# A change to a kernel

A Trainium2 kernel in raw Bass. Each change is traced through the code before it is run; then its result is given, and at the end why.

## The inputs

From the reference program:

~~~python
kernel_name = 'mk_gnn_ffn_d1_gnn_r8_d13a0a'
~~~

The reference program's inputs, by name, type and shape:

~~~text
x: float32 [6250, 256]
src: int32 [206250]
dst: int32 [206250]
edge_type_8: int32 [206250]
node_type_5: int32 [6250]
L0_gnn_basis0: float32 [4, 256, 256]
L0_gnn_comp0: float32 [8, 4]
L0_gnn_root0: float32 [256, 256]
L0_gnn_bias0: float32 [256]
L0_gnn_basis1: float32 [4, 256, 256]
L0_gnn_comp1: float32 [8, 4]
L0_gnn_root1: float32 [256, 256]
L0_gnn_bias1: float32 [256]
L0_gnn_lin_w: float32 [5, 256, 256]
L0_gnn_lin_b: float32 [5, 256]
L0_ffn_gamma: float32 [256]
L0_ffn_beta: float32 [256]
L0_ffn_Wr: float32 [256, 8]
L0_ffn_br: float32 [8]
L0_ffn_W1: float32 [8, 256, 512]
L0_ffn_b1: float32 [8, 512]
L0_ffn_W2: float32 [8, 512, 256]
L0_ffn_b2: float32 [8, 256]
~~~

## The kernel

This version passes the check below. Parts that the changes do not touch are left out, as marked.

~~~python
from contextlib import ExitStack
import math
import concourse.bass as bass
from concourse import mybir
ALU = mybir.AluOpType
ACT = mybir.ActivationFunctionType
AX = mybir.AxisListType
F32 = mybir.dt.float32
BF16 = mybir.dt.bfloat16
I32 = mybir.dt.int32
U32 = mybir.dt.uint32
P = 128
N, D, E, R, NBASIS, TYPES = 6250, 256, 206250, 8, 4, 5
EXPERTS, HID = 8, 512
EPS = 1e-5
HALVES = D // P
# ... lines 17 to 19 left out
BLOCKS = -(-N // BD)
PAIRS = -(-N // P)
# ... lines 22 to 25 left out
RUN = 3
TILES = 18
CAP = TILES * P
EROWS, ECOLS = 125, E // 125
# ... lines 30 to 32 left out
GROUP = 7
GROUPS = PAIRS // GROUP
PARTS = 3
# ... lines 36 to 50 left out
HOT_MAX = R * max(hi - lo for lo, hi in WIN)
class Chain:
    def __init__(self, eng, sem):
        self.eng, self.sem, self.base, self.n = eng, sem, 0, 0
    def begin(self, base):
        self.base, self.n = base, 0
    def link(self, ins):
        self.n += 1
        ins.then_inc(self.sem, 1)
        self.eng.wait_ge(self.sem, self.base + self.n)
def build(nc, x, src, dst, etype, ntype, basis0, comp0, root0, bias0, basis1, comp1, root1, bias1,
          lin_w, lin_b, gamma, beta, Wr, br, W1, b1, W2, b2, out):
    with ExitStack() as ctx:
        def sb(name, shape, dt):
            return ctx.enter_context(nc.sbuf_tensor(name, shape, dt))
        def sem(name):
            return ctx.enter_context(nc.semaphore(name))
# ... lines 68 to 71 left out
        table = [dram("table0", (NPAD, PARTS * D), BF16), dram("table1", (NPAD, PARTS * D), BF16)]
        idx_d = dram("idx_d", (P, BLOCKS, TILES), I32)
        rel_d = dram("rel_d", (P, BLOCKS, TILES), F32)
        inv_d = dram("inv_d", (BLOCKS, SLOTS), F32)
# ... lines 76 to 85 stand in the diff
        linw_sb = sb("linw_sb", [P, TYPES, HALVES, D], F32)
        root_sb = sb("root_sb", [P, HALVES, D], F32)
        wr_sb = sb("wr_sb", [P, HALVES, EXPERTS], F32)
# ... lines 89 to 92 left out
        comp_sb = [small[:, 40:72], sb("comp1_sb", [P, R * NBASIS], F32)[:, :]]
        linb_sb = sb("linb_sb", [TYPES, D], F32)
        b2_sb = sb("b2_sb", [EXPERTS, D], F32)
        br_sb = sb("br_sb", [1, EXPERTS], F32)
# ... lines 97 to 100 left out
        iota8 = sb("iota8", [P, EXPERTS], F32)
        pid = sb("pid", [P, 1], F32)
        hot = sb("hot", [P, 2, HOT_AT[TILES]], BF16)
        idx = sb("idx", [P, 2, TILES], I32)
        rel = sb("rel", [P, 2, TILES], F32)
        inv = sb("inv", [P, 2, SLOTS], F32)
        hcur = sb("hcur", [P, HALVES, P], F32)
        parts = sb("parts", [P, PARTS, D], BF16)
        rest = sb("rest", [P, D], F32)
        xcur = sb("xcur", [P, D], F32)
# ... lines 111 to 121 left out
        xnT = sb("xnT", [P, HALVES, P], F32)
        lg = sb("lg", [P, EXPERTS], F32)
# ... lines 124 to 126 left out
        soft = sb("soft", [P, 4], F32)
        wfull = sb("wfull", [P, 2, EXPERTS], F32)
        wfT = sb("wfT", [EXPERTS, P], F32)
        act = sb("act", [P, 2, HCH, P], F32)
        o = sb("o", [P, D], F32)
        def carve(t, at, n):
            return t[:, at:at + n]
        GW = GROUP * D
        xg = [carve(ffn_w, i * GW, GW).rearrange("p (t d) -> p t d", t=GROUP) for i in range(2)]
        xn = [carve(ffn_w, (2 + i) * GW, GW).rearrange("p (t d) -> p t d", t=GROUP) for i in range(2)]
        grest = carve(ffn_w, 4 * GW, GW).rearrange("p (t d) -> p t d", t=GROUP)
        gparts = [carve(ffn_w, 5 * GW + i * PARTS * GW // 2, PARTS * GW // 2).bitcast(BF16).rearrange(
# ... lines 139 to 143 left out
        grstd = sb("grstd", [P, 2, GROUP], F32)
        gshift = sb("gshift", [P, 2, GROUP], F32)
# ... lines 146 to 153 stand in the diff
        rel_all = hot[:, :, :].rearrange("p a c -> p (a c)").bitcast(F32)[:, 0:BLOCKS * TILES].rearrange(
            "p (b t) -> p b t", t=TILES)
# ... lines 156 to 158 left out
        limit_row = x1[:, 0:BLOCKS]
        before = x1[:, P:P + BLOCKS]
# ... lines 161 to 166 left out
        g_rows = carve(early, 3 * MW, PARTS * D // 2).bitcast(BF16)
# ... lines 168 to 177 left out
        in_window = xg[0].rearrange("p t d -> p (t d)")[:, 0:BLOCKS * TILES].rearrange("p (b t) -> p b t", t=TILES)
        general_i = sb("general_i", [1, 1], I32)
        bank = [ctx.enter_context(nc.psum_tensor(f"bank{i}", [P, 512], F32)) for i in range(8)]
        S = bank[0:2]
        T, T2, C = bank[2], bank[3], bank[4]
# ... lines 183 to 187 left out
        basis_in = [sem(f"basis_in{i}") for i in range(2)]
        ffn_in = sem("ffn_in")
        edges_f = sem("edges_f")
        edges_out = sem("edges_out")
# ... lines 192 to 202 left out
        s_general = sem("s_general")
        tables_out = sem("tables_out")
# ... lines 205 to 211 stand in the diff
        g_var = sem("g_var")
        g_std = sem("g_std")
        ln_var = sem("ln_var")
        ln_std = sem("ln_std")
        margin_done = sem("margin_done")
        tanh_done = sem("tanh_done")
        g_hi = sem("g_hi")
        g_rest = sem("g_rest")
        g_mid = sem("g_mid")
        g_lo = sem("g_lo")
        g_T = sem("g_T")
        g_Tc = sem("g_Tc")
        g_out = [sem(f"g_out{i}") for i in range(2)]
        idx_in = [sem(f"idx_in{i}") for i in range(2)]
        gathered = [sem(f"gathered{k}") for k in range(TILES)]
        used = {k: sem(f"used{k}") for k in range(RUN - 1, TILES, RUN)}
        hot_ready = sem("hot_ready")
        sc_ready = sem("sc_ready")
        tr_done = sem("tr_done")
# ... lines 231 to 275 left out
        def summed(eng, G, h, back=0):
            eng.wait_ge(used[TILES - 1], G * 2 + (START + h + 1 - back))
# ... lines 278 to 281 left out
        x_g = x[0:(GROUPS - 1) * GROUP * P, :].rearrange("(g t p) d -> g p t d", t=GROUP, p=P)
# ... lines 283 to 286 left out
        def _(sp):
            for q in (relu_done, rest_done, o_done, mid_done, lo_done, znT_done, lin_acc, *used.values()):
                sp.sem_inc(q, START)
            for i, a in enumerate((dst, etype, src)):
                sp.dma_start(raw[:, i, :], a.rearrange("(p c) -> p c", p=EROWS)).then_inc(raw_in[i], 16)
            def load_group(i, g):
                if not isinstance(g, int) or g >= 2:
                    sp.wait_ge(g_norm, g - 1)
                if isinstance(g, int) and g == GROUPS - 1:
# ... lines 296 to 299 left out
                else:
                    src_ap = x_g[g] if isinstance(g, int) else x_g[bass.ds(g, 1), :, :, :].rearrange(
                        "a p t d -> (a p) t d")
                    sp.dma_start(xg[i], src_ap).then_inc(xg_in[i], 16)
            load_group(0, 0)
# ... lines 305 to 311 stand in the diff
            sp.dma_start(root_sb[:, :, :], root0.rearrange("(k p) e -> p k e", p=P)).then_inc(weights_in, 16)
            for v, a in ((bias_sb[0], bias0), (bias_sb[1], bias1), (gamma_sb, gamma), (beta_sb, beta)):
                with nc.allow_non_contiguous_dma(reason="256 values once"):
                    sp.dma_start(v, a.rearrange("(k p) -> p k", p=P)).then_inc(weights_in, 16)
            for v, a in zip(comp_sb, (comp0, comp1)):
                sp.dma_start(v, a.rearrange("r b -> (r b)").partition_broadcast(P)).then_inc(weights_in, 16)
            with nc.allow_non_contiguous_dma(reason="4096 values once"):
                sp.dma_start(b1_sb.rearrange("p (e c) -> p e c", e=EXPERTS),
                             b1.rearrange("e (c p) -> p e c", p=P)).then_inc(weights_in, 16)
            sp.dma_start(linb_sb[:, :], lin_b).then_inc(weights_in, 16)
# ... lines 322 to 328 stand in the diff
                sp.wait_ge(g_lo, g + 1)
                dst_ap = tab_g[g] if isinstance(g, int) else tab_g[bass.ds(g, 1), :, :, :].rearrange(
                    "a p t d -> (a p) t d")
                sp.dma_start(dst_ap, gparts[i].rearrange("p t q d -> p t (q d)")).then_inc(g_out[i], 16)
            with sp.Fori(0, (GROUPS - 1) // 2 - 1) as g2:
                for i in range(2):
                    store_group(i, g2 * 2 + i)
                    load_group(i, g2 * 2 + i + 2)
            store_group(0, GROUPS - 3)
            load_group(0, GROUPS - 1)
            store_group(1, GROUPS - 2)
            store_group(0, GROUPS - 1)
# ... lines 341 to 345 left out
            def plain():
                sp.sem_inc(sp_waited, 1)
            def load_edges(h, G, p):
                summed(sp, G, h, back=2)
                plain()
# ... lines 351 to 373 left out
            def store_inv(p):
                sp.wait_ge(sc_ready, p * 2 + 2)
                sp.dma_start(inv_p[bass.ds(p, 1), :, :], inv[0:1, :, :]).then_inc(inv_out, 16)
            with sp.If(general):
                for i in range(2):
                    sp.wait_ge(g_out[i], 16 * (4 - i))
# ... lines 380 to 382 left out
            with sp.Fori(1, PAIRS) as p:
# ... lines 384 to 387 left out
            for i in range(2):
                sp.wait_ge(g_out[i], 16 * (4 - i))
            sp.wait_ge(g_Tc, GROUPS)
# ... lines 391 to 393 left out
                         W2.rearrange("e (c p) d -> p (e c) d", p=P)).then_inc(ffn_in, 16)
            sp.dma_start(linw_sb[:, :, :, :].rearrange("p t k d -> p (t k) d"),
# ... lines 396 to 402 stand in the diff
                sp.dma_start(inv[:, h, :], inv_p[bass.ds(p, 1), h, :].rearrange(
                    "a s -> (a s)").partition_broadcast(P)).then_inc(inv_in[h], 16)
# ... lines 405 to 416 left out
            with sp.Fori(1, PAIRS) as p:
# ... lines 418 to 424 left out
        def _(gp):
            def plain():
                gp.sem_inc(pool_waited, 1)
# ... lines 428 to 434 left out
            gp.iota(limit_row[:, :], [[SLOTS, BLOCKS]], base=0, channel_multiplier=0,
# ... lines 436 to 438 left out
            gp.iota(iota8[:, :], [[1, EXPERTS]], base=0, channel_multiplier=0,
# ... lines 440 to 446 left out
            gp.wait_ge(edges_out, 64)
            gp.indirect_dma_start(out=rows, out_offset=None, in_=key_d[0:E].rearrange("(p c) -> p c", c=ECOLS),
                                  in_offset=bass.IndirectOffsetOnAxis(ap=row_i[0:BLOCKS, 0:1], axis=0)).then_inc(rows_in, 16)
            gp.wait_ge(start_ready, 1)
            for i, a in enumerate((key_d, src_d)):
# ... lines 452 to 470 stand in the diff
                    n = blocks[h]
                    gp.wait_ge(idx_in[h], G * 32 + 32)
                    for k in range(TILES):
                        if k % RUN == 0:
                            gp.wait_ge(used[k + RUN - 1], n)
                            plain()
                        gp.indirect_dma_start(out=slot[:, k, :], out_offset=None, in_=table[layer],
                                              in_offset=bass.IndirectOffsetOnAxis(ap=idx[:, h, k:k + 1], axis=0)).then_inc(gathered[k], 16)
            def general_sums(layer):
# ... lines 480 to 486 left out
                with gp.Fori(0, STEPS) as i:
                    n = i + layer * STEPS
                    gp.wait_ge(edge_idx, n + 1)
                    plain()
# ... lines 491 to 493 left out
                    plain()
                    gp.wait_ge(edge_sum_out, n + 1)
                    plain()
                    gp.indirect_dma_start(out=sums_d, out_offset=bass.IndirectOffsetOnAxis(ap=g_dest, axis=0),
                                          in_=g_sum, in_offset=None, compute_op=ALU.add).then_inc(added, 16)
                    gp.wait_ge(added, n * 16 + 16)
                    plain()
            for i in range(2):
                gp.wait_ge(g_out[i], 16 * (4 - i))
# ... lines 503 to 514 left out
        def _(act_):
            sc = nc.scalar
            def norm_group(i, g):
                act_.wait_ge(g_var, g + 1)
                sc.activation(gvar[:, :], gvar[:, :], ACT.Sqrt, bias=eps_col[:, :]).then_inc(g_std, 1)
                act_.wait_ge(g_stat, g + 1)
                if not isinstance(g, int) or g >= 2:
                    act_.wait_ge(g_Tc, g - 1)
                    act_.wait_ge(g_rest, g - 1)
# ... lines 524 to 526 left out
                last.then_inc(g_norm, 1)
                act_.wait_ge(g_norm, g + 1)
                if not isinstance(g, int) or g >= 2:
                    act_.wait_ge(g_out[i], 8 * (g - i))
                sc.activation(gparts[i][:, :, 0, :], xn[i], ACT.Copy).then_inc(g_hi, 1)
                for j in range(4):
                    n = min(4, 2 * GROUP - 4 * j) // 2
                    act_.wait_ge(g_T, g * 4 + j + 1)
# ... lines 535 to 545 left out
            act_.wait_ge(weights_in, 16 * N_WEIGHTS)
            def relu(layer, G, p):
                act_.wait_ge(tr_done, G + 1)
                if layer == 0:
                    act_.wait_ge(hT_done, p)
                    act_.wait_ge(feat_saved, p)
# ... lines 552 to 555 left out
            def publish(p):
                act_.wait_ge(hT_done, p + 1)
                act_.wait_ge(parts_out, p * 16)
                sc.activation(parts[:, 0, :], T2[:, 0:D], ACT.Copy).then_inc(hi_done, 1)
                act_.wait_ge(rest_done, START + p + 1)
                sc.activation(parts[:, 1, :], rest[:, :], ACT.Copy).then_inc(mid_done, 1)
                act_.wait_ge(lo_done, START + p + 1)
                act_.wait_ge(mid_done, START + p + 1)
                act_.dma_start(tab_p[bass.ds(p, 1), :, :].rearrange("a p d -> (a p) d"),
# ... lines 565 to 567 left out
            with act_.Fori(1, PAIRS) as p:
                relu(0, p, p)
                publish(p)
            def dense(p, n=P):
                act_.wait_ge(out_done, p * 16)
                relu(1, p + PAIRS, p)
                for i in range(2):
                    act_.wait_ge(ln_var, p * 2 + i + 1)
                    sc.activation(std[:, :], mv[:, 1:2], ACT.Sqrt, bias=eps_col[:, :]).then_inc(ln_std, 1)
                act_.wait_ge(znT_done, START + p + 1)
                for k in range(HALVES):
# ... lines 579 to 586 stand in the diff
                        act_.wait_ge(y_ps, p * EXPERTS + e - 1)
                    for c in range(HCH):
# ... lines 589 to 594 stand in the diff
                act_.wait_ge(o_done, START + p + 1)
                act_.dma_start(out[bass.ds(p * P, n), :], o[0:n, :]).then_inc(out_done, 16)
            dense(0)
            with act_.Fori(1, PAIRS - 1) as p:
                dense(p)
            dense(PAIRS - 1, LAST)
            act_.wait_ge(out_done, 16 * PAIRS)
        @block.vector
        def _(dve):
            v = nc.vector
            ch = Chain(dve, s_dve)
            chg = Chain(dve, s_general)
            def plain():
                v.memset(idle[:, :], 0.0)
# ... lines 609 to 619 stand in the diff
            ch.link(v.tensor_scalar(found[B, 0:1], T[B, 0:1], -1.0, 0.0, ALU.add, ALU.max))
            v.tensor_copy(row_i[B, :], found[B, 0:1]).then_inc(row_ready, 1)
            dve.wait_ge(rows_in, 16)
            ch.link(v.tensor_scalar(rows, rows, limit_col[B, 0:1], None, ALU.is_lt))
            ch.link(v.tensor_reduce(found[B, 1:2], rows, AX.X, ALU.add))
# ... lines 625 to 633 stand in the diff
                ch.link(last)
                plain()
                for t in range(GROUP):
                    last = v.bn_aggr(gmv[:, t, :], gstats[:, t, :])
                ch.link(last)
                v.tensor_copy(gvar[:, :], gmv[:, :, 1]).then_inc(g_var, 1)
                dve.wait_ge(g_std, g + 1)
# ... lines 641 to 664 stand in the diff
            for j in range(TILES // 2):
                dve.wait_ge(win_T, j + 1)
                for a in range(2):
# ... lines 668 to 670 left out
                    v.tensor_scalar(rel_all[:, :, k], pb, float(-R * WIN[k][0]), None, ALU.add)
                    last = v.tensor_copy(idx_all[:, :, k], pi)
                last.then_inc(win_copied, 1)
            dve.wait_ge(win_copied, TILES // 2)
            ch.begin(ch.base + ch.n)
            ch.link(v.tensor_scalar(in_window, rel_all, 0.0, None, ALU.is_ge))
            for k in range(TILES):
                last = v.scalar_tensor_tensor(out=in_window[:, :, k], in0=rel_all[:, :, k],
                                              scalar=float(HOT_AT[k + 1] - HOT_AT[k]), in1=in_window[:, :, k],
                                              op0=ALU.is_lt, op1=ALU.mult)
            ch.link(last)
            v.tensor_reduce(found[:, 3:4], in_window, AX.XY, ALU.add).then_inc(matched, 1)
            dve.wait_ge(matched_sum, 1)
            v.tensor_scalar(general_i[:, :], C[0:1, 0:1], float(E), None, ALU.is_lt).then_inc(general_known, 1)
            v.memset(idle[:, :], 0.0).then_inc(tables_ready, 1)
            general = is_general(dve)
            def general_sums(layer):
                dve.wait_ge(below_made, layer + 1)
                with dve.Fori(0, STEPS) as i:
# ... lines 690 to 694 left out
                    chg.link(v.tensor_scalar(same, T[:, 0:P], g_key, None, ALU.is_equal))
                    chg.link(v.tensor_tensor(before_me, same, below, ALU.mult))
                    v.tensor_reduce(g_tmp[:, 0:1], before_me, AX.X, ALU.add).then_inc(same_ready, 1)
                    dve.wait_ge(same_ready, n + 1)
                    v.tensor_scalar(g_tmp[:, 1:2], g_tmp[:, 0:1], 0.5, None, ALU.is_lt)
                    chg.link(v.tensor_tensor(g_tmp[:, 2:3], g_key, spare_row, ALU.subtract))
                    v.scalar_tensor_tensor(out=g_dest, in0=g_tmp[:, 2:3], scalar=g_tmp[:, 1:2], in1=spare_row,
                                           op0=ALU.mult, op1=ALU.add).then_inc(dest_ready, 1)
# ... lines 703 to 719 stand in the diff
                with dve.Else():
                    one_hots_fast(h, G)
            def one_hots_fast(h, G):
                dve.wait_ge(idx_in[h], G * 32 + 32)
                summed(dve, G, h, back=2)
                for k in range(TILES):
# ... lines 726 to 729 left out
            def scale(layer, h, G, p):
                summed(dve, G, h)
                iv = inv[:, h, :]
                if layer == 0:
                    dve.wait_ge(inv_out, p * 16)
                    ch.link(v.tensor_scalar(iv, C[:, :], 1.0, None, ALU.max))
# ... lines 736 to 742 stand in the diff
                        S[k][:, :].rearrange("p (n r) -> p n r", r=R),
                        iv.rearrange("p (n r) -> p n r", r=R), ALU.mult)
                last.then_inc(sc_ready, 1)
            def save(p):
# ... lines 747 to 751 left out
                v.tensor_tensor(rest[:, :], T2[:, 0:D], parts[:, 0, :], ALU.subtract).then_inc(rest_done, 1)
                dve.wait_ge(mid_done, START + p + 1)
                v.tensor_tensor(parts[:, 2, :], rest[:, :], parts[:, 1, :], ALU.subtract).then_inc(lo_done, 1)
            def layer_norm(dst_, src_, count):
                plain()
                ch.link(v.bn_stats(stats[:, :], src_))
                plain()
                v.bn_aggr(mv[:, :], stats[:, :]).then_inc(ln_var, 1)
# ... lines 760 to 771 stand in the diff
                    acc = xcur if j == 0 else x1
                    s = tmask[:, j:j + 1] if j < TYPES else 1.0
                    v.scalar_tensor_tensor(out=x1[:, :], in0=YP[j % 2][:, 0:D], scalar=s, in1=acc[:, :],
                                           op0=ALU.mult, op1=ALU.add).then_inc(lin_acc, 1)
                    dve.wait_ge(lin_acc, START + p * 6 + j + 1)
                dve.wait_ge(znT_done, START + p)
                ch.link(layer_norm(zn[:, :], x1[:, :], p * 2 + 1))
                layer_norm(zn[:, :], zn[:, :], p * 2 + 2).then_inc(zn_done, 1)
            def route(p):
                dve.wait_ge(lg_done, p + 1)
                v.tensor_copy(lg[:, :], T[:, 0:EXPERTS]).then_inc(lg_read, 1)
                dve.wait_ge(lg_read, p + 1)
                plain()
                ch.link(v.max(top[:, :], lg[:, :]))
                plain()
                ch.link(v.max_index(topi[:, :], top[:, :], lg[:, :]))
                v.tensor_copy(topf[:, :], topi[:, 0:2])
                v.tensor_tensor(soft[:, 0:1], top[:, 0:1], top[:, 1:2], ALU.subtract).then_inc(margin_done, 1)
                dve.wait_ge(tanh_done, p + 1)
                v.tensor_scalar(soft[:, 2:3], soft[:, 1:2], 0.5, 0.5, ALU.mult, ALU.add)
                ch.link(v.tensor_scalar(soft[:, 3:4], soft[:, 1:2], -0.5, 0.5, ALU.mult, ALU.add))
                v.tensor_scalar(wfull[:, 0, :], iota8[:, :], topf[:, 0:1], soft[:, 2:3], ALU.is_equal, ALU.mult)
                ch.link(v.tensor_scalar(wfull[:, 1, :], iota8[:, :], topf[:, 1:2], soft[:, 3:4],
# ... lines 795 to 809 stand in the diff
                one_hots(1, g0)
                scale(layer, 0, g0, 0)
# ... lines 812 to 836 stand in the diff
                    assert ch.n == per, ch.n
                ch.begin(base + per * (PAIRS - 2))
                body(PAIRS - 1, more=False)
# ... lines 840 to 845 stand in the diff
            dve.wait_ge(weights_in, 16 * N_WEIGHTS)
# ... lines 847 to 857 stand in the diff
            t = nc.tensor
            pe.wait_ge(s_const, 3)
            pe.wait_ge(s_before, 1)
            t.matmul(T[0:BLOCKS, 0:1], before[0:EROWS, :], ones_f[0:EROWS, 0:1], start=True,
                     stop=True).then_inc(s_count, 1)
            def turn_group(i, g):
                pe.wait_ge(g_norm, g + 1)
                pe.wait_ge(g_Tc, g)
                for j in range(4):
                    n = min(4, 2 * GROUP - 4 * j) // 2
                    for k in range(HALVES):
# ... lines 869 to 875 left out
            with pe.Fori(1, (GROUPS - 1) // 2) as g2:
                for i in range(2):
                    turn_group(i, g2 * 2 + i)
            turn_group(0, GROUPS - 1)
            pe.wait_ge(win_rel, 1)
            for j in range(TILES // 2):
# ... lines 882 to 890 left out
            pe.wait_ge(win_copied, TILES // 2)
# ... lines 892 to 894 left out
            def general_sums(layer):
                with pe.Fori(0, STEPS) as i:
                    n = i + layer * STEPS
                    pe.wait_ge(edge_in, n * 32 + 32)
                    t.matmul(T[:, 0:P], g_key.broadcast_to([P, P]), ident[:, :], start=True,
# ... lines 900 to 902 left out
                    t.matmul(T2[:, D:MCOLS], same, ones_b[:, 0:1], start=True, stop=True)
                    for q in range(PARTS):
# ... lines 905 to 911 stand in the diff
                    for q in range(QUADS):
                        at = slice(q * P, (q + 1) * P)
                        if layer == 0:
                            t.matmul(C[:, at], sums_sb[h][:, q, D:MCOLS].broadcast_to([P, P]), ident[:, :],
                                     start=True, stop=True)
# ... lines 917 to 930 stand in the diff
                                 skip_group_check=True)
                    for f in range(HALVES):
                        for q in range(PARTS):
                            last = t.matmul(S[f][:, R * lo:R * hi],
                                            slot[:, k, q * D + f * P:q * D + (f + 1) * P], oh,
                                            start=(k == 0 and q == 0), stop=(k == TILES - 1 and q == PARTS - 1),
                                            skip_group_check=True)
# ... lines 938 to 944 stand in the diff
                    pe.wait_ge(o_done, START + p)
                for o_ in range(HALVES):
                    n = 0
# ... lines 948 to 957 stand in the diff
                pe.wait_ge(rest_done, START + p)
                for k in range(HALVES):
                    last = t.transpose(T2[:, k * P:(k + 1) * P], hcur[:, k, :], ident[:, :])
                last.then_inc(hT_done, 1)
            def typed(p):
                pe.wait_ge(relu_done, START + p + (PAIRS + 1))
                pe.wait_ge(mask_done, p + 1)
                for j in range(TYPES + 1):
                    if j >= 2:
                        pe.wait_ge(lin_acc, START + p * 6 + (j - 1))
                    Y = YP[j % 2][:, 0:D]
                    if j < TYPES:
                        t.matmul(Y, hcur[:, 0, :], linw_sb[:, j, 0, :], start=True, stop=False)
                        last = t.matmul(Y, hcur[:, 1, :], linw_sb[:, j, 1, :], start=False, stop=True)
# ... lines 972 to 982 stand in the diff
                t.matmul(T[:, 0:EXPERTS], ones_f[0:1, :], br_sb[:, :], start=False, stop=True).then_inc(lg_done, 1)
                def up(e):
                    if e >= 2:
                        pe.wait_ge(h_act, p * EXPERTS + (e - 1))
                    for c in range(HCH):
                        for k in range(HALVES):
                            last = t.matmul(HP[e % 2][:, c * P:(c + 1) * P], w1_sb[:, e, k, c * P:(c + 1) * P],
                                            xnT[:, k, :], start=(k == 0), stop=(k == HALVES - 1))
                    last.then_inc(h_ps, 1)
                def down(e):
                    pe.wait_ge(h_act, p * EXPERTS + (e + 1))
                    if e >= 2:
                        pe.wait_ge(y_acc, p * EXPERTS + (e - 1))
                    else:
                        pe.wait_ge(lin_acc, START + p * 6 + 6)
                    for c in range(HCH):
                        last = t.matmul(YP[e % 2][:, 0:D], act[:, e % 2, c, :], w2_sb[:, e, c, :],
                                        start=(c == 0), stop=(c == HCH - 1))
                    last.then_inc(y_ps, 1)
                up(0)
                up(1)
                for e in range(EXPERTS):
                    down(e)
                    if e + 2 < EXPERTS:
                        up(e + 2)
                    if e == 1:
                        pe.wait_ge(wf_done, p + 1)
                        t.transpose(T2[0:EXPERTS, 256:256 + P], wfull[:, 0, :], ident[:, :]).then_inc(wfT_ps, 1)
                    if e == 5:
                        pe.wait_ge(wfT_done, p + 1)
                        t.matmul(T[:, 0:D], wfT[:, :], b2_sb[:, :], start=True, stop=True).then_inc(b2_ps, 1)
            pe.wait_ge(g_Tc, GROUPS)
            pe.wait_ge(weights_in, 16 * N_WEIGHTS)
            with pe.If(general):
# ... lines 1017 to 1023 stand in the diff
                aggregate(0, 1, p)
                turn(p - 1)
            transform(0, PAIRS - 1, PAIRS - 1)
            turn(PAIRS - 1)
            with pe.If(general):
# ... lines 1029 to 1046 stand in the diff
        'L0_gnn_lin_b', 'L0_ffn_gamma', 'L0_ffn_beta', 'L0_ffn_Wr', 'L0_ffn_br', 'L0_ffn_W1', 'L0_ffn_b1',
        'L0_ffn_W2', 'L0_ffn_b2']
def kernel(**inputs):
# ... lines 1050 to 1059 left out
    args.append(nc.dram_tensor("out_0_dram", (N, D), _mybir.dt.float32, kind="ExternalOutput").ap())
# ... lines 1061 to 1063 left out
~~~

## The check

Each version is built for the chip and then run in the instruction-level simulator with its race detector on. The run must end, and the outputs must be finite and agree with the reference within bounds. A version can fail by a data race, a semaphore race, a deadlock, NaN or inf, wrong values, a read of memory that it has not written, or a refusal by the build. The simulator fills memory that was never written with NaN and refuses most reads of bytes that still belong to an earlier tile.

## Change 1, to the kernel above

~~~diff
--- before.py
+++ after.py
@@ -76,10 +76,9 @@
         sums_d = dram("sums_d", (MROWS, MCOLS), F32)
         featT = sb("featT", [P, HALVES, NPAD], F32)
         slot = sb("slot", [P, TILES, PARTS * D], BF16)
-        wrel = sb("wrel", [P, R, HALVES, D], F32)
+        basis_sb = sb("basis_sb", [P, NBASIS, HALVES, D], F32)
+        mixed = sb("mixed", [P, NBASIS, HALVES, P], F32)
         scaled = sb("scaled", [P, HALVES, R, P], F32)
-        basis = scaled[:, :, :, :].rearrange("p a r n -> p (a r n)").rearrange(
-            "p (b k e) -> p b k e", b=NBASIS, k=HALVES)
         ffn_w = sb("ffn_w", [P, HALVES * EXPERTS * HID + EXPERTS * HCH * D], F32)
         w1_sb = ffn_w[:, 0:HALVES * EXPERTS * HID].rearrange("p (e k h) -> p e k h", e=EXPERTS, k=HALVES)
         w2_sb = ffn_w[:, HALVES * EXPERTS * HID:].rearrange("p (e c d) -> p e c d", e=EXPERTS, c=HCH)
@@ -146,8 +145,9 @@
         early = slot[:, :, :].rearrange("p t d -> p (t d)").bitcast(F32)
         raw = early[0:EROWS, 0:3 * ECOLS].bitcast(I32).rearrange("p (a c) -> p a c", a=3)
         win = early[0:BLOCKS, 0:2 * CAP].rearrange("p (a c) -> p a c", a=2)
-        late = wrel[:, :, :, :].rearrange("p r k d -> p (r k d)")
-        edge_f = late[0:EROWS, 0:2 * ECOLS].rearrange("p (a c) -> p a c", a=2)
+        late = scaled[:, :, :, :].rearrange("p a r n -> p (a r n)")
+        edge_f = [late[0:EROWS, 0:ECOLS],
+                  basis_sb[:, :, :, :].rearrange("p b k d -> p (b k d)")[0:EROWS, 0:ECOLS]]
         rows = linw_sb[:, :, :, :].rearrange("p t k d -> p (t k d)")[0:BLOCKS, 0:ECOLS]
         idx_all = carve(ffn_w, 5 * GW + PARTS * GW, BLOCKS * TILES).bitcast(I32).rearrange(
             "p (b t) -> p b t", t=TILES)
@@ -205,7 +205,7 @@
         pool_waited = sem("pool_waited")
         sp_waited = sem("sp_waited")
         s_dve = sem("s_dve")
-        s_wrel = sem("s_wrel")
+        mixed_ready = sem("mixed_ready")
         xg_in = [sem(f"xg_in{i}") for i in range(2)]
         g_stat = sem("g_stat")
         g_norm = sem("g_norm")
@@ -305,7 +305,7 @@
             load_group(1, 1)
             sp.wait_ge(edges_f, 2)
             for i, a in enumerate((key_d, src_d)):
-                sp.dma_start(a[0:E].rearrange("(p c) -> p c", p=EROWS), edge_f[:, i, :]).then_inc(edges_out, 16)
+                sp.dma_start(a[0:E].rearrange("(p c) -> p c", p=EROWS), edge_f[i]).then_inc(edges_out, 16)
             sp.wait_ge(s_const, 1)
             for i, a in enumerate((key_d, src_d)):
                 sp.dma_start(a[E:EWINDOWS * CAP].rearrange("(p c) -> p c", p=PADROWS), padt[i]).then_inc(edges_out, 16)
@@ -322,7 +322,9 @@
             sp.dma_start(b2_sb[:, :], b2).then_inc(weights_in, 16)
             sp.dma_start(br_sb[:, :], br.rearrange("(a e) -> a e", a=1)).then_inc(weights_in, 16)
             sp.dma_start(wr_sb[:, :, :], Wr.rearrange("(k p) e -> p k e", p=P)).then_inc(weights_in, 16)
-            sp.dma_start(basis, basis0.rearrange("b (k p) e -> p b k e", p=P)).then_inc(basis_in[0], 16)
+            sp.wait_ge(edges_out, 64)
+            sp.dma_start(basis_sb[:, :, :, :].rearrange("p b k e -> p (b k) e"),
+                         basis0.rearrange("b (k p) e -> p (b k) e", p=P)).then_inc(basis_in[0], 16)
             def store_group(i, g):
                 sp.wait_ge(g_hi, g + 1)
                 sp.wait_ge(g_mid, g + 1)
@@ -396,7 +398,8 @@
                          lin_w.rearrange("t (k p) d -> p (t k) d", p=P)).then_inc(ffn_in, 16)
             sp.wait_ge(tr_done, PAIRS)
             sp.dma_start(root_sb[:, :, :], root1.rearrange("(k p) e -> p k e", p=P)).then_inc(basis_in[1], 16)
-            sp.dma_start(basis, basis1.rearrange("b (k p) e -> p b k e", p=P)).then_inc(basis_in[1], 16)
+            sp.dma_start(basis_sb[:, :, :, :].rearrange("p b k e -> p (b k) e"),
+                         basis1.rearrange("b (k p) e -> p (b k) e", p=P)).then_inc(basis_in[1], 16)
             sp.wait_ge(inv_out, 16 * PAIRS)
             def load_inv(h, G, p):
                 sp.wait_ge(sc_ready, (G * 2 + h) - 1)
@@ -452,19 +455,6 @@
                 gp.indirect_dma_start(out=win[:, i, :], out_offset=None,
                                       in_=a.rearrange("(p c) -> p c", c=CAP),
                                       in_offset=bass.IndirectOffsetOnAxis(ap=start_i[0:BLOCKS, 0:1], axis=1)).then_inc(win_in, 16)
-            def mid(i, g):
-                gp.wait_ge(g_rest, g + 1)
-                gp.wait_ge(g_out[i], 16 * ((g - i) // 2) if isinstance(g, int) else 8 * (g - i))
-                gp.tensor_copy(gparts[i][:, :, 1, :], grest).then_inc(g_mid, 1)
-            mid(0, 0)
-            mid(1, 1)
-            with gp.Fori(1, (GROUPS - 1) // 2) as g2:
-                for i in range(2):
-                    gp.wait_ge(g_rest, g2 * 2 + i + 1)
-                    gp.wait_ge(g_out[i], g2 * 16)
-                    plain()
-                    gp.tensor_copy(gparts[i][:, :, 1, :], grest).then_inc(g_mid, 1)
-            mid(0, GROUPS - 1)
             def gathers(layer, G):
                 blocks = [gp.snap(G * 2 + (START + h)) for h in range(2)]
                 for h in range(2):
@@ -579,8 +569,6 @@
                     last = sc.activation(xnT[:, k, :], T2[:, k * P:(k + 1) * P], ACT.Identity,
                                          bias=beta_sb[:, k:k + 1], scale=gamma_sb[:, k:k + 1])
                 last.then_inc(xnT_done, 1)
-                act_.wait_ge(margin_done, p + 1)
-                sc.activation(soft[:, 1:2], soft[:, 0:1], ACT.Tanh, scale=0.5).then_inc(tanh_done, 1)
                 for e in range(EXPERTS):
                     act_.wait_ge(h_ps, p * EXPERTS + e + 1)
                     if e >= 2:
@@ -589,6 +577,9 @@
                         last = sc.activation(act[:, e % 2, c, :], HP[e % 2][:, c * P:(c + 1) * P], ACT.Gelu,
                                              bias=b1_sb[:, e * HCH + c:e * HCH + c + 1])
                     last.then_inc(h_act, 1)
+                    if e == 0:
+                        act_.wait_ge(margin_done, p + 1)
+                        sc.activation(soft[:, 1:2], soft[:, 0:1], ACT.Tanh, scale=0.5).then_inc(tanh_done, 1)
                     if e == 4:
                         act_.wait_ge(wfT_ps, p + 1)
                         sc.activation(wfT[:, :], T2[0:EXPERTS, 256:256 + P], ACT.Copy).then_inc(wfT_done, 1)
@@ -609,11 +600,11 @@
             dve.wait_ge(s_const, 3)
             for i in range(3):
                 dve.wait_ge(raw_in[i], 16)
-            v.scalar_tensor_tensor(out=edge_f[:, 0, :], in0=raw[:, 0, :], scalar=float(R), in1=raw[:, 1, :],
+            v.scalar_tensor_tensor(out=edge_f[0], in0=raw[:, 0, :], scalar=float(R), in1=raw[:, 1, :],
                                    op0=ALU.mult, op1=ALU.add).then_inc(edges_f, 1)
-            v.tensor_copy(edge_f[:, 1, :], raw[:, 2, :]).then_inc(edges_f, 1)
+            v.tensor_copy(edge_f[1], raw[:, 2, :]).then_inc(edges_f, 1)
             dve.wait_ge(edges_f, 2)
-            v.tensor_scalar(before[0:EROWS, :], limit_row[0:EROWS, :], edge_f[:, 0, 0:1], None,
+            v.tensor_scalar(before[0:EROWS, :], limit_row[0:EROWS, :], edge_f[0][:, 0:1], None,
                             ALU.is_gt).then_inc(s_before, 1)
             dve.wait_ge(s_count, 1)
             B = slice(0, BLOCKS)
@@ -625,9 +616,10 @@
             ch.link(v.scalar_tensor_tensor(out=found[B, 2:3], in0=found[B, 0:1], scalar=float(ECOLS),
                                            in1=found[B, 1:2], op0=ALU.mult, op1=ALU.add))
             v.tensor_copy(start_i[B, :], found[B, 2:3]).then_inc(start_ready, 1)
-            def group(i, g):
+            def group_stats(i, g):
                 dve.wait_ge(xg_in[i], 8 * (g - i) + 16 + (16 if isinstance(g, int) and g == GROUPS - 1 else 0))
-                dve.wait_ge(g_norm, g)
+                if not isinstance(g, int) or g >= 1:
+                    dve.wait_ge(g_norm, g)
                 plain()
                 for t in range(GROUP):
                     last = v.bn_stats(gstats[:, t, :], xg[i][:, t, :])
@@ -641,24 +633,30 @@
                 ch.link(v.reciprocal(grstd[:, i, :], gvar[:, :]))
                 v.scalar_tensor_tensor(out=gshift[:, i, :], in0=gmv[:, :, 0], scalar=-1.0,
                                        in1=grstd[:, i, :], op0=ALU.mult, op1=ALU.mult).then_inc(g_stat, 1)
+            def group_parts(i, g):
                 dve.wait_ge(g_hi, g + 1)
-                dve.wait_ge(g_mid, g)
-                dve.wait_ge(g_lo, g)
+                if not isinstance(g, int) or g >= 1:
+                    dve.wait_ge(g_lo, g)
                 v.tensor_tensor(grest, xn[i], gparts[i][:, :, 0, :], ALU.subtract).then_inc(g_rest, 1)
+                dve.wait_ge(g_rest, g + 1)
+                v.tensor_copy(gparts[i][:, :, 1, :], grest).then_inc(g_mid, 1)
                 dve.wait_ge(g_mid, g + 1)
                 v.tensor_tensor(gparts[i][:, :, 2, :], grest, gparts[i][:, :, 1, :],
                                 ALU.subtract).then_inc(g_lo, 1)
             GL = 3
-            ch0 = ch.n
-            group(0, 0)
-            group(1, 1)
-            assert ch.n == ch0 + 2 * GL
+            group_stats(0, 0)
+            group_stats(1, 1)
+            group_parts(0, 0)
+            ch0 = ch.n - 2 * GL
             with dve.Fori(1, (GROUPS - 1) // 2) as g2:
                 for i in range(2):
                     ch.begin(g2 * (2 * GL) + (ch0 + i * GL))
-                    group(i, g2 * 2 + i)
+                    group_stats(i, g2 * 2 + i)
+                    group_parts(1 - i, g2 * 2 + i - 1)
             ch.begin(ch0 + GL * (GROUPS - 1))
-            group(0, GROUPS - 1)
+            group_stats(0, GROUPS - 1)
+            group_parts(1, GROUPS - 2)
+            group_parts(0, GROUPS - 1)
             dve.wait_ge(win_in, 32)
             v.tensor_scalar(win[:, 0, :], win[:, 0, :], limit_col[B, 0:1], None,
                             ALU.subtract).then_inc(win_rel, 1)
@@ -703,17 +701,19 @@
                     dve.wait_ge(edge_sum, n + 1)
                     v.tensor_copy(g_sum, T2[:, 0:MCOLS]).then_inc(edge_sum_out, 1)
                     assert chg.n == 3
-            def relations(layer):
-                dve.wait_ge(basis_in[layer], 16 * (layer + 1))
-                for b in range(NBASIS):
-                    for r in range(R):
-                        s = comp_sb[layer][:, r * NBASIS + b:r * NBASIS + b + 1]
-                        if b == 0:
-                            last = v.tensor_scalar(wrel[:, r, :, :], basis[:, b, :, :], s, None, ALU.mult)
-                        else:
-                            last = v.scalar_tensor_tensor(out=wrel[:, r, :, :], in0=basis[:, b, :, :], scalar=s,
-                                                          in1=wrel[:, r, :, :], op0=ALU.mult, op1=ALU.add)
-                    ch.link(last) if b < NBASIS - 1 else last.then_inc(s_wrel, 1)
+            def mix_bases(layer, first, last_):
+                for j in range(first, last_):
+                    r, b = divmod(j, NBASIS)
+                    s = comp_sb[layer][:, r * NBASIS + b:r * NBASIS + b + 1]
+                    if r == 0:
+                        ins = v.tensor_scalar(mixed[:, b, :, :], scaled[:, :, r, :], s, None, ALU.mult)
+                    else:
+                        ins = v.scalar_tensor_tensor(out=mixed[:, b, :, :], in0=scaled[:, :, r, :], scalar=s,
+                                                     in1=mixed[:, b, :, :], op0=ALU.mult, op1=ALU.add)
+                    if b == NBASIS - 1 and r < R - 1:
+                        ch.link(ins)
+                if last_ == R * NBASIS:
+                    ins.then_inc(mixed_ready, 1)
             def one_hots(h, G):
                 with dve.If(general):
                     pass
@@ -736,7 +736,8 @@
                     ch.link(v.reciprocal(iv, iv))
                 else:
                     dve.wait_ge(inv_in[h], p * 16 + 16)
-                dve.wait_ge(tr_done, G)
+                if h == 0:
+                    dve.wait_ge(mixed_ready, G)
                 for k in range(HALVES):
                     last = v.tensor_tensor(
                         scaled[:, k, :, h * BD:(h + 1) * BD].rearrange("p r n -> p n r"),
@@ -760,12 +761,13 @@
                 dve.wait_ge(ln_std, count)
                 ch.link(v.reciprocal(rstd[:, :], std[:, :]))
                 return v.tensor_scalar(dst_, src_, mv[:, 0:1], rstd[:, 0:1], ALU.subtract, ALU.mult)
-            def typed(p):
+            def masks(p):
                 dve.wait_ge(node_in, p * 48 + 48)
                 v.tensor_scalar(tmask[:, :], iota8[:, 0:TYPES], ntcol[:, 0:1], None, ALU.is_equal)
                 v.tensor_scalar(tmaskT[:, :], ntrow[:, :], pid[0:TYPES, 0:1], None,
                                 ALU.is_equal).then_inc(mask_done, 1)
                 dve.wait_ge(mask_done, p + 1)
+            def typed(p):
                 dve.wait_ge(o_done, START + p)
                 for j in range(TYPES + 1):
                     dve.wait_ge(lin_ps, p * 6 + j + 1)
@@ -795,15 +797,17 @@
                                         ALU.is_equal, ALU.mult))
                 v.tensor_tensor(wfull[:, 0, :], wfull[:, 0, :], wfull[:, 1, :], ALU.add).then_inc(wf_done, 1)
                 dve.wait_ge(wf_done, p + 1)
-            def mix(p):
+            def mix(p, between=lambda e: None):
                 for e in range(EXPERTS):
                     dve.wait_ge(y_ps, p * EXPERTS + e + 1)
                     acc = x1 if e == 0 else o
                     v.scalar_tensor_tensor(out=o[:, :], in0=YP[e % 2][:, 0:D], scalar=wfull[:, 0, e:e + 1],
                                            in1=acc[:, :], op0=ALU.mult, op1=ALU.add).then_inc(y_acc, 1)
                     dve.wait_ge(y_acc, p * EXPERTS + e + 1)
+                    between(e)
                 dve.wait_ge(b2_ps, p + 1)
                 v.tensor_tensor(o[:, :], o[:, :], T[:, 0:D], ALU.add).then_inc(o_done, 1)
+            MIXES = R * NBASIS
             def layer_steps(layer):
                 g0 = layer * PAIRS
                 one_hots(0, g0)
@@ -812,25 +816,35 @@
                 one_hots(0, g0 + 1)
                 scale(layer, 1, g0, 0)
                 one_hots(1, g0 + 1)
+                if layer == 1:
+                    dve.wait_ge(tr_done, g0)
+                mix_bases(layer, 0, MIXES)
                 base = ch.base + ch.n
                 def body(p, more=True):
                     G = p + g0
+                    if layer == 1:
+                        masks(p - 1)
                     scale(layer, 0, G, p)
-                    if more:
-                        one_hots(0, G + 1)
                     if layer == 0:
+                        if more:
+                            one_hots(0, G + 1)
                         scale(layer, 1, G, p)
                         if more:
                             one_hots(1, G + 1)
                         save(p - 1)
-                    else:
-                        typed(p - 1)
-                        scale(layer, 1, G, p)
-                        if more:
-                            one_hots(1, G + 1)
-                        route(p - 1)
-                        mix(p - 1)
-                per = 4 if layer == 0 else 5 + 4
+                        dve.wait_ge(tr_done, G)
+                        mix_bases(layer, 0, MIXES)
+                        return
+                    typed(p - 1)
+                    scale(layer, 1, G, p)
+                    route(p - 1)
+                    dve.wait_ge(tr_done, G)
+                    def between(e):
+                        mix_bases(layer, e * MIXES // EXPERTS, (e + 1) * MIXES // EXPERTS)
+                        if more and e in (1, 4):
+                            one_hots(e // 4, G + 1)
+                    mix(p - 1, between)
+                per = 4 + R - 1 if layer == 0 else 5 + 4 + R - 1
                 with dve.Fori(1, PAIRS - 1) as p:
                     ch.begin(p * per + (base - per))
                     body(p)
@@ -840,6 +854,7 @@
                 if layer == 0:
                     save(PAIRS - 1)
                 else:
+                    masks(PAIRS - 1)
                     typed(PAIRS - 1)
                     route(PAIRS - 1)
                     mix(PAIRS - 1)
@@ -847,11 +862,9 @@
             dve.wait_ge(tables_out, 32)
             with dve.If(general):
                 general_sums(0)
-            relations(0)
             layer_steps(0)
             with dve.If(general):
                 general_sums(1)
-            relations(1)
             layer_steps(1)
         @block.tensor
         def _(pe):
@@ -905,7 +918,7 @@
                         last = t.matmul(T2[:, 0:D], same, g_rows[:, q * D:(q + 1) * D], start=(q == 0),
                                         stop=(q == PARTS - 1))
                     last.then_inc(edge_sum, 1)
-            def aggregate(layer, h, G):
+            def aggregate(layer, h, G, late=lambda: None):
                 pe.wait_ge(sc_ready, G * 2 + h)
                 with pe.If(general):
                     pe.wait_ge(sums_in[h], G * 16 + 16)
@@ -917,14 +930,17 @@
                         for f in range(HALVES):
                             last = t.transpose(S[f][:, at], sums_sb[h][:, q, f * P:(f + 1) * P], ident[:, :])
                     last.then_inc(used[TILES - 1], 1)
+                    late()
                 with pe.Else():
-                    aggregate_fast(layer, h, G)
-            def aggregate_fast(layer, h, G):
+                    aggregate_fast(layer, h, G, late)
+            def aggregate_fast(layer, h, G, late):
                 pe.wait_ge(hot_ready, G * 2 + h + 1)
                 full = pe.snap(G * 32 + (h * 16 + 16)) if not isinstance(G, int) else G * 32 + h * 16 + 16
                 for k in range(TILES):
                     lo, hi = WIN[k]
                     oh = hot[:, h, HOT_AT[k]:HOT_AT[k + 1]]
+                    if k == TILES - RUN:
+                        late()
                     pe.wait_ge(gathered[k], full)
                     if layer == 0:
                         t.matmul(C[:, R * lo:R * hi], ones_b[:, :], oh, start=(k == 0), stop=(k == TILES - 1),
@@ -938,7 +954,7 @@
                     if k % RUN == RUN - 1:
                         last.then_inc(used[k], 1)
             def transform(layer, G, p):
-                pe.wait_ge(sc_ready, G * 2 + 2)
+                pe.wait_ge(mixed_ready, G + 1)
                 if layer == 0:
                     pe.wait_ge(relu_done, START + p)
                 else:
@@ -948,10 +964,10 @@
                     for k in range(HALVES):
                         t.matmul(T[:, o_ * P:(o_ + 1) * P], root_sb[:, k, o_ * P:(o_ + 1) * P],
                                  featT[:, k, bass.ds(p * P, P)], start=(k == 0), stop=False)
-                        for r in range(R):
+                        for b in range(NBASIS):
                             n += 1
-                            last = t.matmul(T[:, o_ * P:(o_ + 1) * P], wrel[:, r, k, o_ * P:(o_ + 1) * P],
-                                            scaled[:, k, r, :], start=False, stop=(n == R * HALVES))
+                            last = t.matmul(T[:, o_ * P:(o_ + 1) * P], basis_sb[:, b, k, o_ * P:(o_ + 1) * P],
+                                            mixed[:, b, k, :], start=False, stop=(n == NBASIS * HALVES))
                 last.then_inc(tr_done, 1)
             def turn(p):
                 pe.wait_ge(relu_done, START + p + 1)
@@ -972,11 +988,12 @@
                     else:
                         last = t.matmul(Y, tmaskT[:, :], linb_sb[:, :], start=True, stop=True)
                     last.then_inc(lin_ps, 1)
-            def experts(p):
+            def turn_normed(p):
                 pe.wait_ge(zn_done, p + 1)
                 for k in range(HALVES):
                     last = t.transpose(T2[:, k * P:(k + 1) * P], zn[:, k * P:(k + 1) * P], ident[:, :])
                 last.then_inc(znT_done, 1)
+            def experts(p):
                 pe.wait_ge(xnT_done, p + 1)
                 for k in range(HALVES):
                     t.matmul(T[:, 0:EXPERTS], xnT[:, k, :], wr_sb[:, k, :], start=(k == 0), stop=False)
@@ -1017,7 +1034,7 @@
                 general_sums(0)
             aggregate(0, 0, 0)
             aggregate(0, 1, 0)
-            pe.wait_ge(s_wrel, 1)
+            pe.wait_ge(basis_in[0], 16)
             with pe.Fori(1, PAIRS) as p:
                 aggregate(0, 0, p)
                 transform(0, p - 1, p - 1)
@@ -1029,18 +1046,18 @@
                 general_sums(1)
             aggregate(1, 0, PAIRS)
             aggregate(1, 1, PAIRS)
-            pe.wait_ge(s_wrel, 2)
             pe.wait_ge(basis_in[1], 32)
             pe.wait_ge(ffn_in, 48)
             pe.wait_ge(feat_saved, PAIRS)
             with pe.Fori(1, PAIRS) as p:
+                transform(1, p + (PAIRS - 1), p - 1)
                 aggregate(1, 0, p + PAIRS)
-                transform(1, p + (PAIRS - 1), p - 1)
                 typed(p - 1)
-                aggregate(1, 1, p + PAIRS)
+                aggregate(1, 1, p + PAIRS, lambda: turn_normed(p - 1))
                 experts(p - 1)
             transform(1, 2 * PAIRS - 1, PAIRS - 1)
             typed(PAIRS - 1)
+            turn_normed(PAIRS - 1)
             experts(PAIRS - 1)
 _INS = ['x', 'src', 'dst', 'edge_type_8', 'node_type_5', 'L0_gnn_basis0', 'L0_gnn_comp0', 'L0_gnn_root0',
         'L0_gnn_bias0', 'L0_gnn_basis1', 'L0_gnn_comp1', 'L0_gnn_root1', 'L0_gnn_bias1', 'L0_gnn_lin_w',
~~~

### Trace

1. Hunks in order.
 - `wrel` goes; `basis_sb` [P,4,2,256] and `mixed` [P,4,2,128] come; `scaled` loses its `basis` alias.
 - `edge_f` becomes a pair: one plane in `scaled`, one in `basis_sb`.
 - Semaphore `s_wrel` becomes `mixed_ready`.
 - SP: stores use `edge_f[i]`; the basis0 load follows `wait_ge(edges_out, 64)`; both basis loads target `basis_sb`.
 - GpSimd: `mid` is removed. ACT: the Tanh moves after Gelu e=0.
 - DVE: `group` splits into `group_stats`/`group_parts`; `mix_bases` replaces `relations`; `scale` waits `mixed_ready` for h=0; `masks` splits from `typed`; `mix` takes `between`; `per` changes.
 - PE: `late` hook, `transform` over bases, `turn_normed` split out, layer-1 order changed.

2. Space and aliases. Per partition, 16384 B leave and 8192 + 4096 B come, so use shrinks by 4 KiB. Each `edge_f` plane needs 1650 floats of 2048, so both fit. `basis_sb` is rewritten only after `sp.wait_ge(edges_out, 64)`, which counts all four stores. `scaled` is first written by `scale` after DVE's `wait_ge(rows_in, 16)`, whose gather was issued after GpSimd's `wait_ge(edges_out, 64)`. Both aliases close. Whether an omitted line carves `late` beyond 2048 floats cannot be seen.

3. Does the SP wait block normalisation? The four stores are issued before it and need `edges_f` and `s_const`, neither of which depends on later SP work. The basis view `p (b k) e` merges cleanly, since two k steps of 32768 make one b step of 65536. PE waits `basis_in[0]` 16 and later `basis_in[1]` 32; the basis1 load follows `tr_done, PAIRS`. Closed.

4. Group pipeline, GROUPS = 7. DVE order: stats 0, 1, parts 0, stats 2, parts 1, stats 3, parts 2, stats 4, parts 3, stats 5, parts 4, stats 6, parts 5, 6. SP issues load 2 after store 0, which needs parts 0: already ahead of stats 2. Load 3 follows store 1, needing parts 1, ahead of stats 3. Load 6 follows store 4, needing parts 4, ahead of stats 6. ACT norm(3) needs `g_rest` 2, given by parts 1. No cycle.
 The removed GpSimd waits on `g_out` guarded slice 1 of `gparts`. ACT waits `g_out[i], 8 * (g - i)` before `g_hi`, and DVE waits `g_hi, g + 1`, so the guard survives. `grest` is reused only after `wait_ge(g_lo, g)`, whose producer followed `g_mid`. Chain numbers: three links per stats, none in parts, so `ch0 = ch.n - 2 * GL` is the old base. Closed.

5. Chain counts with mixing. Layer 0: two links in each `scale`, plus R-1 = 7, is 11. Layer 1: five in `typed`, four in `route`, seven in mixing, is 16. Both match `per`. Each `between(e)` covers four steps, one r; the last call increments `mixed_ready`. At p=1 the base is `base`, at p=48 it is `base + 47*per`. Closed.

6. `mixed` reuse: body p waits `tr_done, G` before overwriting, so PE has read pair G-1. PE waits `mixed_ready, G + 1`. `scale` h=0 waits `mixed_ready, G` before overwriting `scaled`. For layer 1, G=49 is met by the 49 layer-0 mixes. Write-after-read is covered.

7. Who orders the new DVE reads of `scaled` after DVE's own writes? Formerly PE read it under `sc_ready`; now `mix_bases` opens with `scaled[:, :, r, :]` and no wait. The writer ends with `last.then_inc(sc_ready, 1)`.
 Layer-0 body: `save(p - 1)` lies between. It increments `rest_done` from an op after `scale(layer, 1, G, p)`; ACT's copy waits that and increments `mid_done`, which DVE waits for. DVE is strict FIFO, so the scale is complete. Layer-1 body: `route` has chain waits after the scale. Both bodies close.

8. The prologue has neither. Its lines are `scale(layer, 1, g0, 0)`, `one_hots(1, g0 + 1)`, for layer 1 `wait_ge(tr_done, g0)`, then `mix_bases(layer, 0, MIXES)`. Layer 0: `scale(1)` raises `sc_ready` to 2. `one_hots_fast(1, 1)` waits `idx_in[1]` at 64 and `used[17]` at 2+START+2-2 = START+2. That value means aggregate (G=0,h=1) has ended, which `scale(1)` itself already waited for. So it says nothing about that scale's own writes. In layer 1, `tr_done` 49 is the last layer-0 transform, also earlier. `one_hots` adds no chain links (the count of 11 leaves no room), and its hot writes signal PE.
 Then the four r=0 operations read `scaled` halves that include columns 64..127 just written by `scale(1)`. The first `ch.link` comes only after b=3, so r≥1 is covered and r=0 is not.

9. Could `idx_in` cover it through SP's `store_inv(0)`, which waits `sc_ready` 2? That needs `store_inv(0)` before the edge load for (h=1, G=1); those loop lines are left out. The edge load itself shows only `summed(..., back=2)`. For layer 1, `load_inv(1, g0+1)` waits `sc_ready` 2·g0+2, but its place relative to the edge load is also left out. No printed line supplies the order.
 Do intervening hot writes suffice? The Trainium skill's VectorE page states that DRAIN is not a visibility fence and that a same-engine read-after-write wants a semaphore; it measured one intervening op as removing staleness on the chip. A detector working on ordering would still see no edge. The kernel itself links `mixed` reuse at a distance of four instructions.

10. Remaining places. Layer-1 PE: transform, aggregate h=0, typed, aggregate h=1 with `turn_normed` at k=15. `zn_done` comes from DVE `typed`, which precedes `scale(1)`, so no cycle. `turn_normed` writes T2 while S is open, a different bank; T2's former reader ended before `xnT_done`. `transform` still waits `o_done` before T is reused. Tanh after Gelu e=0 needs only `margin_done`, which follows `lg_done`, issued before up(0). `masks` before `scale(0)` needs `node_in`; SP's placement of that load is not visible.

11. Weighing: values, counts and cross-engine waits hold. The one open place is the prologue read of `scaled` by `mix_bases`, unordered after `scale(layer, 1, g0, 0)` on the same engine. It is met at the first pair on every schedule unless an unseen SP order covers it. The forecast is a data race reported there.

Verdict before the run: it fails with a data race (chance of passing: 38 in 100).

### Result

The version failed with a data race.

~~~text
RaceCondition: Single-core race (core 0)
READ(scaled) without proper synchronization with prior op WRITE(scaled) which is DVE instruction #283, but this READ is only synchronized with DVE instructions through #282.
Prior Instruction I-1856 : DVE TensorTensor wait:S[s_dve]>=31 out=[dt.float32@scaled_set+64:[[2048, 128], [1, 64], [128, 8]]] in=[dt.float32@bank0_set:[[512, 128], [1, 512]], dt.float32@inv_set+512:[[1024, 128], [1, 512]]] op=AluOpType.mult 
Current Instruction I-1882 : DVE TensorScalarPtr out=[dt.float32@mixed_set:[[1024, 128], [1, 256]]] in=[dt.float32@scaled_set:[[2048, 128], [1024, 2], [1, 128]], dt.float32@small_set+40:[[96, 128], [1, 1]]] op0=AluOpType.mult reverse0=False op1=AluOpType.bypass reverse1=False apply_transpose=False is_tensor_scalar_addr=False is_scalar_tensor_tensor=False is_tensor_tensor_scan=False negate_second_output=False 
~~~

## Trying a fix

Step 8 of the trace names this fault. DVE #283, writing scaled_set+64 from bank0, is the k=0 write of the prologue's `scale(layer, 1, g0, 0)`; I-1882 is the first `mix_bases` read, covered only through #282. Waiting on `sc_ready` at `g0 * 2 + 2` covers both halves, in both layers.

~~~diff
--- before.py
+++ after.py
@@ -817,4 +817,5 @@
                 scale(layer, 1, g0, 0)
                 one_hots(1, g0 + 1)
+                dve.wait_ge(sc_ready, g0 * 2 + 2)
                 if layer == 1:
                     dve.wait_ge(tr_done, g0)
~~~

Each `scale` adds one to `sc_ready`, so the prologue reaches 2 in layer 0 and 100 in layer 1, already issued before the wait. Later increments follow it on the same engine, and no chain link or byte of space is added. The loop bodies are ordered through `save` and `route`. The remaining risk is a later fault hidden by this one, chiefly left-out SP loads against the reordered layer-1 work. Chance of passing: 82 in 100.

The patched version passed the check.

The pass confirms that one wait on `sc_ready` in the prologue orders the read, and that the check finds no second fault behind it; the patched version was not run on a chip. It cures the fault and keeps the whole change. It gives up only the freedom to start the first mixing before that scale completes. To cover each pair's own scale, the wait could stand at the head of `mix_bases` only if the pair's number were passed to it. Layer 1's wait was not tested alone.

## Why change 1 failed

The rule is in the message: a same-engine read needs synchronisation with the write before it. The Trainium skill's VectorE page agrees that DRAIN does not make such a read safe. Before the change PE read `scaled`, behind `pe.wait_ge(sc_ready, G * 2 + 2)` in `transform`. Chip harm is unclear: the page measured one intervening DVE op removing staleness, and the fast path puts one-hot writes between.

The trace in hindsight. The forecast was right, and step 8 decided it. Recounted, its START+2, the 11 and 16 chain links, the 49 pairs and the r=0 window hold. One clause of step 10 is wrong: the last reader of T2 before `turn_normed` is, from the second pair on, the `wfT` copy at e=4, which comes after `xnT_done`; `pe.wait_ge(wfT_done, p + 1)` covers it, so that step's conclusion stands. Step 9 rested on left-out SP lines (the `store_inv` and edge-load order); the result settles that nothing there supplied the order in layer 0. Its doubt about intervening hot writes is settled for the checker if the run took the fast arm, and not for the chip. The patched version leaves the loop bodies alone and passes, which bears out step 7's closing of them under the check. It adds the wait in both layers' prologues, so whether layer 1 would have failed without it stays open.

To carry over. When a consumer moves from another engine onto the producer's own VectorE queue, check that an explicit drain, or a wait that proves the completion of the producer or of a later compute instruction in that queue, directly or through another engine's signal, still comes before it. Check the prologue apart from the loop body, where other work may supply the wait.
